# A change to a kernel

A Trainium2 kernel in Tile for eight cores. Each change is traced through the code before it is run; then its result is given, and at the end why.

## The inputs

From the reference program:

~~~python
kernel_name = 'mk_flamingo_gated_d1_seqx_r8_45d129'
~~~

The reference program's inputs, by name, type and shape, before any split over the cores:

~~~text
x: bfloat16 [2, 256, 256]
ctx_512: bfloat16 [2, 512, 64]
g_xattn: bfloat16 [1]
g_ffn: bfloat16 [1]
L0_xattn_Wq: bfloat16 [2048, 256]
L0_xattn_w_kc_q: bfloat16 [16, 128, 192]
L0_xattn_w_kc_kv: bfloat16 [16, 128, 64]
L0_xattn_W_qr: bfloat16 [16, 192, 64]
L0_xattn_W_kr: bfloat16 [16, 64, 64]
L0_xattn_Wo: bfloat16 [256, 2048]
L0_ffn_gate_w: bfloat16 [64, 256]
L0_ffn_gu_w: bfloat16 [64, 128, 256]
L0_ffn_dp_w: bfloat16 [64, 256, 64]
L0_ffn_sh_gate_w: bfloat16 [64, 256]
L0_ffn_sh_up_w: bfloat16 [64, 256]
L0_ffn_sh_down_w: bfloat16 [256, 64]
L0_ffn_sh_gate1_w: bfloat16 [1, 256]
~~~

## The kernel

This version passes the check below.

~~~python
import numpy as np
from concourse import mybir
from concourse.masks import make_identity
AF = mybir.ActivationFunctionType
ALU = mybir.AluOpType
AX = mybir.AxisListType
BF = mybir.dt.bfloat16
F32 = mybir.dt.float32
ALL = ("core_a", "core_b", "hbm")
def input_shard_spec():
    return {
        "x": ("core_a", ("core_b", "hbm"), None),
        "ctx_512": ("core_a", None, None),
        "L0_xattn_Wq": (ALL, None),
        "L0_xattn_w_kc_q": (ALL, None, None),
        "L0_xattn_w_kc_kv": (ALL, None, None),
        "L0_xattn_W_qr": (ALL, None, None),
        "L0_xattn_W_kr": (ALL, None, None),
        "L0_xattn_Wo": (None, ALL),
        "L0_ffn_gu_w": (ALL, None, None),
        "L0_ffn_dp_w": (ALL, None, None),
    }
def rope_table():
    d = np.arange(0, 64, 2, dtype=np.float32)
    inv = 1.0 / 10000.0 ** (d / 64)
    t = np.arange(512, dtype=np.float32)
    fr = t[:, None] * inv[None, :].astype(np.float32)
    sin = np.repeat(np.sin(fr), 2, axis=-1)
    cos = np.repeat(np.cos(fr), 2, axis=-1)
    sin[:, :32] *= -1.0
    tab = np.stack([cos.reshape(128, 4, 64), sin.reshape(128, 4, 64)], axis=1)
    return np.ascontiguousarray(tab.astype(np.float32)).reshape(128, 512)
ENG = mybir.EngineType
def kernel(tc, ins, outs):
    nc = tc.nc
    tab_d = nc.inline_tensor(rope_table(), name="rope_tab")
    with tc.sbuf_pool(name="sb", bufs=1) as sb, tc.psum_pool(name="ps", bufs=1) as ps:
        with tc.manual_schedule(engines={ENG.PE, ENG.DVE, ENG.Activation, ENG.Pool, ENG.SP}):
            body(tc, nc, ins, outs[0], tab_d, sb, ps)
def body(tc, nc, ins, out, tab_d, sb, ps):
    V, A, G, T = nc.vector, nc.scalar, nc.gpsimd, nc.tensor
    mm = T.matmul
    def S(shape, dt, name):
        return sb.tile(shape, dt, name=name)
    cnt = [0]
    def P(tag, shape=(128, 512), dt=F32):
        cnt[0] += 1
        return ps.tile(list(shape), dt, tag=tag, bufs=2, name=f"p{tag}{cnt[0]}")
    x_own = S([64, 256], BF, "x_own")
    ctx = S([128, 4, 64], BF, "ctx")
    tab = S([128, 2, 4, 64], F32, "tab")
    wq = S([128, 2, 256], BF, "wq")
    wkq = S([128, 2, 192], BF, "wkq")
    wkv = S([128, 2, 64], BF, "wkv")
    wqr = S([96, 2, 2, 64], BF, "wqr")
    wkr = S([64, 2, 64], BF, "wkr")
    wo = S([128, 2, 256], BF, "wo")
    s1 = S([128, 256], BF, "s1")
    s2 = S([65, 256], BF, "s2")
    shd = S([128, 2, 64], BF, "shd")
    gw = S([128, 4, 256], BF, "gw")
    uw = S([128, 4, 256], BF, "uw")
    dpw = S([128, 2, 8, 64], BF, "dpw")
    gx = S([128, 2], BF, "gx")
    D1, D2 = nc.sync.dma_start, nc.scalar.dma_start
    D1(out=x_own[:], in_=ins["x"][0])
    D2(out=wkq[:], in_=ins["L0_xattn_w_kc_q"][:].rearrange("h k q -> k h q"))
    D1(out=wq[:], in_=ins["L0_xattn_Wq"][:].rearrange("(h k) d -> k h d", h=2))
    D2(out=wqr[:], in_=ins["L0_xattn_W_qr"][:].rearrange("h (c p) r -> p h c r", c=2))
    A.preload_act_table_set("natural_log_exp_and_others")
    D1(out=ctx[:], in_=ins["ctx_512"][0].rearrange("(p j) d -> p j d", j=4))
    D1(out=wkr[:], in_=ins["L0_xattn_W_kr"][:].rearrange("h d r -> d h r"))
    D1(out=tab[:].rearrange("p a j d -> p (a j d)"), in_=tab_d[:])
    D1(out=wo[:], in_=ins["L0_xattn_Wo"][:].rearrange("(c n) k -> n c k", c=2))
    D1(out=gx[:, 0:1], in_=ins["g_xattn"][:].unsqueeze(0).to_broadcast([128, 1]))
    D1(out=gx[:, 1:2], in_=ins["g_ffn"][:].unsqueeze(0).to_broadcast([128, 1]))
    D1(out=wkv[:], in_=ins["L0_xattn_w_kc_kv"][:].rearrange("h k d -> k h d"))
    gs = ins["L0_ffn_gu_w"][:].rearrange("(q e) i d -> e i q d", e=2)
    for e2 in range(2):
        D1(out=gw[64 * e2:64 * e2 + 64], in_=gs[e2, 0:64])
    for e2 in range(2):
        D1(out=uw[64 * e2:64 * e2 + 64], in_=gs[e2, 64:128])
    for c in range(2):
        D1(out=dpw[:, c], in_=ins["L0_ffn_dp_w"][:, 128 * c:128 * c + 128, :].rearrange("e p i -> p e i"))
    D1(out=s1[0:64, :], in_=ins["L0_ffn_gate_w"][:])
    D1(out=s1[64:128, :], in_=ins["L0_ffn_sh_gate_w"][:])
    D1(out=s2[0:64, :], in_=ins["L0_ffn_sh_up_w"][:])
    D1(out=s2[64:65, :], in_=ins["L0_ffn_sh_gate1_w"][:])
    D1(out=shd[:], in_=ins["L0_ffn_sh_down_w"][:].rearrange("(c p) i -> p c i", c=2))
    ident = S([128, 128], BF, "ident")
    ident2 = S([128, 64], BF, "ident2")
    sel = S([128, 4, 128], BF, "sel")
    selt = S([128, 4, 64], BF, "selt")
    eps = S([128, 1], F32, "eps")
    wtr = S([128, 8, 64], BF, "wtr")
    q0 = S([128, 8, 64], BF, "q0")
    q1 = S([128, 8, 64], BF, "q1")
    ka0 = S([128, 4, 128], BF, "ka0")
    ka1 = S([128, 4, 128], BF, "ka1")
    kv = S([128, 4, 132], BF, "kv")
    dum = S([128, 512], BF, "dum")
    xnT_all = S([128, 8, 2, 64], BF, "xnT_all")
    o_all = S([128, 8, 256], BF, "o_all")
    xn1T_all = S([128, 8, 2, 64], BF, "xn1T_all")
    rec = S([128, 4, 256], BF, "rec")
    fin_all = S([64, 8, 256], BF, "fin_all")
    V.memset(dum[:], 0.0)
    V.memset(eps[:], 1e-5)
    make_identity(nc, ident[:])
    V.memset(q0[64:128], 0.0)
    V.memset(q1[0:64], 0.0)
    pd = P("D")
    for i in range(10):
        mm(pd[:], dum[:, 0:128], dum[:], start=True, stop=True)
    def ln_stats(src, nm):
        st = S([64, 6], F32, nm + "st")
        ag = S([64, 2], F32, nm + "ag")
        lv = S([64, 2], F32, nm + "lv")
        V.bn_stats(st[:], src)
        V.bn_aggr(ag[:], st[:])
        A.activation(lv[:, 0:1], ag[:, 1:2], AF.Ln, bias=eps[0:64])
        A.activation(lv[:, 1:2], lv[:, 0:1], AF.Exp, scale=-0.5)
        xc = S([64, 256], BF, nm + "xc")
        V.tensor_scalar(xc[:], src, ag[:, 0:1], None, op0=ALU.subtract)
        dg = S([64, 64], BF, nm + "dg")
        V.tensor_scalar(dg[:], ident[0:64, 0:64], lv[:, 1:2], None, op0=ALU.mult)
        return xc, dg
    def ln_T(xc, dg, nm):
        pt = P("C", (128, 2, 64))
        for c in range(2):
            mm(pt[:, c], xc[:, 128 * c:128 * c + 128], dg[:], start=True, stop=True)
        xT = S([128, 2, 64], BF, nm + "xT")
        return pt, xT
    with tc.collective(
        replica_groups=[list(range(8))],
        shared_outs=[xnT_all[:], o_all[:], xn1T_all[:], rec[:], fin_all[:], q0[0:64], q1[64:128], wtr[0:8]],
        sems=9,
    ) as cc:
        sems = cc.sems
        bc = cc.remote_dma_broadcast_einops
        G.memset(wtr[:], 0.0)
        G.memset(ka0[64:128], 1.0)
        G.memset(ka1[0:64], 1.0)
        G.memset(kv[:, :, 128:129], 1.0)
        xc, dg = ln_stats(x_own[:], "l1")
        t1 = S([96, 2, 2, 256], BF, "t1")
        pus = []
        for u, tag in enumerate("AABB"):
            h, c = u // 2, u % 2
            pu = P(tag, (96, 256))
            mm(pu[:], wkq[:, h, 96 * c:96 * c + 96], wq[:, h, :], start=True, stop=True)
            pus.append(pu)
        V.tensor_copy(t1[:, 0, 0], pus[0][:])
        A.copy(t1[:, 0, 1], pus[1][:])
        pt, xT = ln_T(xc, dg, "l1")
        V.tensor_copy(xT[:], pt[:])
        bc(xnT_all[:], xT[:], remote_sem=sems[0], repeat="R p c t -> S p R c t")
        V.tensor_copy(t1[:, 1, 0], pus[2][:])
        A.copy(t1[:, 1, 1], pus[3][:])
        pk = P("C", (64, 2, 64), BF)
        for h in range(2):
            T.transpose(pk[:, h], wkr[:, h, :], ident[0:64, 0:64])
        p2 = [P("A", (64, 256)), P("B", (64, 256))]
        t2 = S([64, 2, 256], BF, "t2")
        for h in range(2):
            for c in range(2):
                mm(p2[h][:], wqr[:, h, c, :], t1[:, h, c, :], start=(c == 0), stop=(c == 1))
        wkrT = S([64, 2, 64], BF, "wkrT")
        A.copy(wkrT[:], pk[:])
        V.tensor_copy(t2[:, 0], p2[0][:])
        A.copy(t2[:, 1], p2[1][:])
        p3 = P("D", (128, 2, 2, 64))
        mh = S([128, 2, 128], BF, "mh")
        for h in range(2):
            for c in range(2):
                mm(p3[:, c, h], t2[:, h, 128 * c:128 * c + 128], wkrT[:, h, :], start=True, stop=True)
        A.copy(mh[:].rearrange("p c (h k) -> p c h k", h=2), p3[:])
        r1 = S([128, 4, 64], F32, "r1")
        r2 = S([128, 4, 64], F32, "r2")
        V.tensor_tensor(r1[:], ctx[:], tab[:, 0], op=ALU.mult)
        V.tensor_tensor(r2[:, :, 0:32], ctx[:, :, 32:64], tab[:, 1, :, 0:32], op=ALU.mult)
        V.tensor_tensor(r2[:, :, 32:64], ctx[:, :, 0:32], tab[:, 1, :, 32:64], op=ALU.mult)
        V.tensor_tensor(kv[:, :, 0:64], r1[:], r2[:], op=ALU.add)
        V.tensor_copy(kv[:, :, 64:128], kv[:, :, 0:64])
        cc.wait_inc(sems[0], 16, acquire=[xnT_all[:]])
        pqs = [P("A", (128, 4, 64)), P("B", (128, 4, 64))]
        for k in range(2):
            for c in range(2):
                mm(pqs[k][:], mh[:, c, :], xnT_all[:, 4 * k:4 * k + 4, c, :], start=(c == 0), stop=(c == 1))
        qs = S([128, 8, 64], BF, "qs")
        V.tensor_copy(qs[:, 0:4], pqs[0][:])
        A.copy(qs[:, 4:8], pqs[1][:])
        bc(q0[0:64], qs[0:64], remote_sem=sems[1], rearrange="R p S t -> S p R t")
        bc(q1[64:128], qs[64:128], remote_sem=sems[2], rearrange="R p S t -> S p R t")
        pkv = [P("C", (128, 4, 128), BF), P("D", (128, 4, 128), BF)]
        for j in range(4):
            T.transpose(pkv[0][:, j], kv[:, j, 0:128], ident[:])
        for j in range(4):
            T.transpose(pkv[1][:, j], kv[:, j, 0:128], ident[:])
        V.tensor_copy(ka0[0:64], pkv[0][0:64])
        A.copy(ka1[64:128], pkv[1][64:128])
        ga = S([128, 8], F32, "ga")
        A.activation(ga[:, 0:2], gx[:], AF.Abs)
        A.activation(ga[:, 2:4], ga[:, 0:2], AF.Exp, scale=-2.0)
        A.activation(ga[:, 4:6], gx[:], AF.Sign)
        tg = S([128, 4], F32, "tg")
        V.tensor_scalar(tg[:, 0:2], ga[:, 2:4], -1.0, 1.0, op0=ALU.mult, op1=ALU.add)
        V.tensor_scalar(tg[:, 2:4], ga[:, 2:4], 1.0, None, op0=ALU.add)
        V.reciprocal(tg[:, 2:4], tg[:, 2:4])
        V.tensor_tensor(tg[:, 0:2], tg[:, 0:2], tg[:, 2:4], op=ALU.mult)
        V.tensor_tensor(tg[:, 0:2], tg[:, 0:2], ga[:, 4:6], op=ALU.mult)
        po = P("A", (128, 2, 2, 128), BF)
        for h in range(2):
            for c in range(2):
                T.transpose(po[:, h, c], wo[:, c, 128 * h:128 * h + 128], ident[:])
        woT = S([128, 2, 256], BF, "woT")
        V.tensor_copy(woT[:], po[:].rearrange("p h c n -> p h (c n)"))
        po2 = P("B", (128, 256))
        for h in range(2):
            mm(po2[64 * h:64 * h + 64, :], wkv[:, h, :], woT[:, h, :], start=True, stop=True)
        osb = S([128, 256], BF, "osb")
        A.activation(osb[:], po2[:], AF.Copy, scale=tg[:, 0:1])
        bc(o_all[:], osb[:], remote_sem=sems[3], repeat="R p f -> S p R f")
        V.tensor_tensor(ident2[:], ident[:, 0:64], ident[:, 64:128], op=ALU.add)
        gT = S([128, 4, 2, 128], BF, "gT")
        uT = S([128, 4, 2, 128], BF, "uT")
        dT = S([128, 4, 2, 128], BF, "dT")
        ws = S([128, 2, 193], BF, "ws")
        shdT = S([64, 2, 128], BF, "shdT")
        def prep_gu(src, dst, pp, tag, eng):
            pw = P(tag, (128, 2, 2, 128), BF)
            for p in range(2):
                for c in range(2):
                    T.transpose(pw[:, p, c], src[:, 2 * pp + p, 128 * c:128 * c + 128], ident[:])
            eng(dst[:, 2 * pp:2 * pp + 2], pw[:])
        def prep_d(c, tag, eng):
            pw = P(tag, (128, 4, 128), BF)
            for p in range(4):
                T.transpose(pw[:, p], dpw[:, c, 2 * p:2 * p + 2, :].rearrange("p e i -> p (e i)"), ident[:])
            eng(dT[:, :, c, :], pw[:])
        def prep_s(c, tag, eng):
            pw = P(tag, (128, 2, 128), BF)
            T.transpose(pw[:, 0], s1[:, 128 * c:128 * c + 128], ident[:])
            T.transpose(pw[:, 1, 0:65], s2[:, 128 * c:128 * c + 128], ident[0:65, 0:65])
            eng(ws[:, c], pw[:].rearrange("p a b -> p (a b)")[:, 0:193])
        def prep_sh(tag, eng):
            pw = P(tag, (64, 2, 128), BF)
            for c in range(2):
                T.transpose(pw[:, c], shd[:, c, :], ident[:])
            eng(shdT[:], pw[:])
        prep_gu(gw, gT, 0, "C", V.tensor_copy)
        prep_gu(gw, gT, 1, "D", A.copy)
        prep_gu(uw, uT, 0, "C", V.tensor_copy)
        cc.wait_inc(sems[1], 16, acquire=[q0[0:64]])
        cc.wait_inc(sems[2], 16, acquire=[q1[64:128]])
        nm = S([128, 8], F32, "nm")
        ctxn = S([128, 4, 2, 64], BF, "ctxn")
        ctxT = S([128, 4, 128], BF, "ctxT")
        ex = S([128, 4, 2, 4, 128], BF, "ex")
        px = P("D", (64, 256))
        mm(px[:], ident[0:64, 0:64], x_own[:], start=True, stop=False)
        def scores(r):
            pa = P("A")
            mm(pa[64:128], q0[:, r, :], ka0[:].rearrange("p j l -> p (j l)"), start=True, stop=True)
            mm(pa[0:64], q1[:, r, :], ka1[:].rearrange("p j l -> p (j l)"), start=True, stop=True)
            V.tensor_reduce(nm[:, r:r + 1], pa[:], axis=AX.X, op=ALU.max, negate=True)
        def diag(g):
            rs = slice(2 * g, 2 * g + 2)
            V.tensor_tensor(q0[64:128, rs], ident2[64:128].unsqueeze(1).to_broadcast([64, 2, 64]),
                            nm[64:128, rs].unsqueeze(2).to_broadcast([64, 2, 64]), op=ALU.mult)
            G.tensor_tensor(q1[0:64, rs], ident2[0:64].unsqueeze(1).to_broadcast([64, 2, 64]),
                            nm[0:64, rs].unsqueeze(2).to_broadcast([64, 2, 64]), op=ALU.mult)
        def expo(g):
            for h, (q, ka) in enumerate(((q0, ka0), (q1, ka1))):
                pb = P("B", (128, 4, 128))
                for j in range(4):
                    mm(pb[:, j], ka[:, j, :], q[:, 2 * g:2 * g + 2, :].rearrange("p r t -> p (r t)"), start=True, stop=True)
                A.activation(ex[:, g, h], pb[:], AF.Exp)
        pcs = {}
        def pv(g):
            pc = P("C", (128, 2, 65))
            pcs[g] = pc
            for h in range(2):
                for j in range(4):
                    mm(pc[:, h], ex[:, g, h, j, :], kv[:, j, 64:129], start=(j == 0), stop=(j == 3))
        def norm(g):
            pc = pcs[g]
            ri = S([128, 2], F32, f"ri{g}")
            V.reciprocal(ri[:], pc[:, :, 64])
            V.tensor_tensor(ctxn[:, g], pc[:, :, 0:64], ri[:].unsqueeze(2).to_broadcast([128, 2, 64]), op=ALU.mult)
        def oproj(g):
            pct = P("C", (128, 128), BF)
            T.transpose(pct[:], ctxn[:, g].rearrange("p h d -> p (h d)"), ident[:])
            A.copy(ctxT[:, g], pct[:])
        def oproj2(g):
            for r in (2 * g, 2 * g + 1):
                mm(px[:], ctxT[:, g, 64 * (r % 2):64 * (r % 2) + 64], o_all[:, r, :], start=False, stop=(r == 7))
        scores(0)
        scores(1)
        prep_gu(uw, uT, 1, "C", A.copy)
        diag(0)
        scores(2)
        prep_d(0, "C", A.copy)
        expo(0)
        scores(3)
        diag(1)
        scores(4)
        prep_d(1, "C", A.copy)
        expo(1)
        pv(0)
        scores(5)
        diag(2)
        norm(0)
        scores(6)
        cc.wait_inc(sems[3], 16, acquire=[o_all[:]])
        oproj(0)
        expo(2)
        pv(1)
        scores(7)
        diag(3)
        norm(1)
        oproj2(0)
        oproj(1)
        expo(3)
        oproj2(1)
        pv(2)
        norm(2)
        oproj(2)
        prep_s(0, "A", A.copy)
        oproj2(2)
        pv(3)
        prep_s(1, "A", V.tensor_copy)
        prep_sh("A", A.copy)
        norm(3)
        oproj(3)
        oproj2(3)
        G.memset(sel[:], 0.0)
        for p in range(4):
            G.tensor_copy(
                sel[0:8, p, :].rearrange("p (e i) -> p e i", e=2),
                ident[0:8, 2 * p:2 * p + 2].unsqueeze(2).to_broadcast([8, 2, 64]),
            )
        i16 = S([128, 16], BF, "i16")
        xc2, dg2 = ln_stats(px[:], "l2")
        pt2, xn1T = ln_T(xc2, dg2, "l2")
        V.tensor_copy(xn1T[:], pt2[:])
        bc(xn1T_all[:], xn1T[:], remote_sem=sems[4], repeat="R p c t -> S p R c t")
        pr = P("C", (64, 193))
        for c in range(2):
            mm(pr[:], xn1T[:, c, :], ws[:, c, :], start=(c == 0), stop=(c == 1))
        nmx = S([64, 1], F32, "nmx")
        V.tensor_reduce(nmx[:], pr[:, 0:64], axis=AX.X, op=ALU.max, negate=True)
        le = S([64, 64], F32, "le")
        A.activation(le[:], pr[:, 0:64], AF.Exp, bias=nmx[:])
        A.preload_act_table_set("silu_and_others")
        t8 = S([64, 8], F32, "t8")
        V.max(t8[:], pr[:, 0:64])
        wu = S([64, 64], F32, "wu")
        wsum = S([64, 2], F32, "wsum")
        V.scalar_tensor_tensor(wu[:], pr[:, 0:64], t8[:, 7:8], le[:], op0=ALU.is_ge, op1=ALU.mult, accum_out=wsum[:, 0:1])
        V.reciprocal(wsum[:, 1:2], wsum[:, 0:1])
        wn = S([64, 64], BF, "wn")
        V.tensor_scalar(wn[:], wu[:], wsum[:, 1:2], tg[0:64, 1:2], op0=ALU.mult, op1=ALU.mult)
        pwt = P("D", (64, 64), BF)
        T.transpose(pwt[:], wn[:], ident[0:64, 0:64])
        wts = S([64, 64], BF, "wts")
        V.tensor_copy(wts[:], pwt[:])
        bc(wtr[0:8], wts[:], remote_sem=sems[5], rearrange="R (S e) t -> S e R t", sizes={"S": 8})
        x1 = S([64, 256], F32, "x1")
        V.tensor_copy(x1[:], px[:])
        V.tensor_copy(i16[:], ident[:, 0:16])
        for k in range(1, 8):
            V.tensor_tensor(i16[:], i16[:], ident[:, 16 * k:16 * k + 16], op=ALU.add)
        G.memset(selt[:], 0.0)
        for t in range(4):
            G.tensor_copy(selt[:, t, 16 * t:16 * t + 16], i16[:])
        cc.wait_inc(sems[4], 16, acquire=[xn1T_all[:]])
        def xcols(c, t):
            return xn1T_all[:, :, c, 16 * t:16 * t + 16]
        pds = {}
        its, iws, sgs, pus, wbs, pgs = {}, {}, {}, {}, {}, {}
        def gate(p):
            pg = P("A", (128, 4, 8, 16))
            xv = xn1T_all[:].rearrange("p r c (t i) -> p c t r i", t=4)
            for c in range(2):
                mm(pg[:], gT[:, p, c, :], xv[:, c], start=(c == 0), stop=(c == 1))
            sg = S([128, 512], BF, f"sg{p}")
            A.activation(sg[:], pg[:].rearrange("p t r i -> p (t r i)"), AF.Silu)
            sgs[p] = sg
        def up(p):
            pu = P("B", (128, 4, 8, 16))
            xv = xn1T_all[:].rearrange("p r c (t i) -> p c t r i", t=4)
            for c in range(2):
                mm(pu[:], uT[:, p, c, :], xv[:, c], start=(c == 0), stop=(c == 1))
            it = S([128, 512], BF, f"it{p}")
            V.tensor_tensor(it[:], pu[:].rearrange("p t r i -> p (t r i)"), sgs[p][:], op=ALU.mult)
            its[p] = it
        def wgt(p):
            pwb = P("C", (128, 4, 8, 16))
            mm(pwb[:], sel[:, p, :], wtr[:].rearrange("p r (t i) -> p t r i", t=4), start=True, stop=True)
            wb = S([128, 512], BF, f"wb{p}")
            A.copy(wb[:], pwb[:].rearrange("p t r i -> p (t r i)"))
            iw = S([128, 512], BF, f"iw{p}")
            V.tensor_tensor(iw[:], its[p][:], wb[:], op=ALU.mult)
            iws[p] = iw
        def down(p):
            for k in range(2):
                if p == 0:
                    pds[k] = P("D", (128, 2, 256))
                for t2_ in range(2):
                    t = 2 * k + t2_
                    mm(pds[k][:, t2_], iws[p][:, 128 * t:128 * t + 128], dT[:, p].rearrange("p c n -> p (c n)"),
                       start=(p == 0 and t2_ == 0), stop=(p == 3 and t2_ == 1))
        gate(0)
        up(0)
        gate(1)
        up(1)
        cc.wait_inc(sems[5], 16, acquire=[wtr[0:8]])
        wgt(0)
        gate(2)
        up(2)
        wgt(1)
        gate(3)
        up(3)
        down(0)
        wgt(2)
        down(1)
        wgt(3)
        down(2)
        down(3)
        part = S([128, 4, 256], BF, "part")
        V.tensor_copy(part[:, 0:2], pds[0][:])
        A.copy(part[:, 2:4], pds[1][:])
        bc(rec[:, 0:2], part[:, 0:2], remote_sem=sems[6], rearrange="R (S i) t f -> S (R i) t f", sizes={"S": 8})
        bc(rec[:, 2:4], part[:, 2:4], remote_sem=sems[7], rearrange="R (S i) t f -> S (R i) t f", sizes={"S": 8})
        shs = S([64, 64], BF, "shs")
        A.activation(shs[:], pr[:, 64:128], AF.Silu)
        sm = S([64, 3], F32, "sm")
        A.activation(sm[:, 0:1], pr[:, 192:193], AF.Tanh, scale=0.5)
        shi = S([64, 64], BF, "shi")
        V.tensor_tensor(shi[:], pr[:, 128:192], shs[:], op=ALU.mult)
        psi = P("A", (64, 64), BF)
        T.transpose(psi[:], shi[:], ident[0:64, 0:64])
        shiT = S([64, 64], BF, "shiT")
        V.tensor_copy(shiT[:], psi[:])
        psh = P("B", (64, 256))
        mm(psh[:], shiT[:], shdT[:].rearrange("p c n -> p (c n)"), start=True, stop=True)
        V.tensor_scalar(sm[:, 1:2], sm[:, 0:1], 0.5, 0.5, op0=ALU.mult, op1=ALU.add)
        V.tensor_scalar(sm[:, 2:3], sm[:, 1:2], tg[0:64, 1:2], None, op0=ALU.mult)
        base = S([64, 256], F32, "base")
        V.scalar_tensor_tensor(base[:], psh[:], sm[:, 2:3], x1[:], op0=ALU.mult, op1=ALU.add)
        fin = S([64, 256], BF, "fin")
        pf = P("A", (64, 256))
        for k in range(2):
            cc.wait_inc(sems[6 + k], 16, acquire=[rec[:, 2 * k:2 * k + 2]])
            for t in (2 * k, 2 * k + 1):
                mm(pf[:], selt[:, t, :], rec[:, t, :], start=(t == 0), stop=(t == 3))
        V.tensor_tensor(fin[:], pf[:], base[:], op=ALU.add)
        bc(fin_all[:], fin[:], remote_sem=sems[8], repeat="R p f -> S p R f")
        cc.wait_inc(sems[8], 16, acquire=[fin_all[:]])
    nc.sync.dma_start(out=out[:, :, :].rearrange("b (r t) d -> t (b r) d", t=64), in_=fin_all[:])
~~~

## The check

Each version is built for the chip and then run in the instruction-level simulator with its race detector on. The run must end, and the outputs must be finite and agree with the reference within bounds. A version can fail by a data race, a semaphore race, a deadlock, NaN or inf, wrong values, a read of memory that it has not written, or a refusal by the build. The simulator fills memory that was never written with NaN and refuses most reads of bytes that still belong to an earlier tile. Tile gives a tile its slot at its first write; tiles of one tag take their slots in the order in which the code first writes them, while other ready work may be reordered; a deadlock over slots is found when the kernel is built.

## Change 1, to the kernel above

~~~diff
--- before.py
+++ after.py
@@ -25,11 +25,10 @@
     inv = 1.0 / 10000.0 ** (d / 64)
     t = np.arange(512, dtype=np.float32)
     fr = t[:, None] * inv[None, :].astype(np.float32)
-    sin = np.repeat(np.sin(fr), 2, axis=-1)
-    cos = np.repeat(np.cos(fr), 2, axis=-1)
-    sin[:, :32] *= -1.0
-    tab = np.stack([cos.reshape(128, 4, 64), sin.reshape(128, 4, 64)], axis=1)
-    return np.ascontiguousarray(tab.astype(np.float32)).reshape(128, 512)
+    sin, cos = np.sin(fr), np.cos(fr)
+    sin[:, :16] *= -1.0
+    tab = np.stack([cos.reshape(128, 4, 32), sin.reshape(128, 4, 32)], axis=1)
+    return np.ascontiguousarray(tab.astype(np.float32)).reshape(128, 256)
 ENG = mybir.EngineType
 def kernel(tc, ins, outs):
     nc = tc.nc
@@ -43,12 +42,12 @@
     def S(shape, dt, name):
         return sb.tile(shape, dt, name=name)
     cnt = [0]
-    def P(tag, shape=(128, 512), dt=F32):
+    def P(bank, shape=(128, 512), dt=F32):
         cnt[0] += 1
-        return ps.tile(list(shape), dt, tag=tag, bufs=2, name=f"p{tag}{cnt[0]}")
-    x_own = S([64, 256], BF, "x_own")
+        return ps.tile(list(shape), dt, tag=f"b{bank}", bufs=1, name=f"p{bank}_{cnt[0]}")
+    x_own = S([64, 260], BF, "x_own")
     ctx = S([128, 4, 64], BF, "ctx")
-    tab = S([128, 2, 4, 64], F32, "tab")
+    tab = S([128, 2, 4, 32], F32, "tab")
     wq = S([128, 2, 256], BF, "wq")
     wkq = S([128, 2, 192], BF, "wkq")
     wkv = S([128, 2, 64], BF, "wkv")
@@ -63,18 +62,18 @@
     dpw = S([128, 2, 8, 64], BF, "dpw")
     gx = S([128, 2], BF, "gx")
     D1, D2 = nc.sync.dma_start, nc.scalar.dma_start
-    D1(out=x_own[:], in_=ins["x"][0])
+    A.preload_act_table_set("natural_log_exp_and_others")
+    D1(out=x_own[:, 0:256], in_=ins["x"][0])
+    D2(out=wqr[:], in_=ins["L0_xattn_W_qr"][:].rearrange("h (c p) r -> p h c r", c=2))
+    D1(out=wkr[:], in_=ins["L0_xattn_W_kr"][:].rearrange("h d r -> d h r"))
     D2(out=wkq[:], in_=ins["L0_xattn_w_kc_q"][:].rearrange("h k q -> k h q"))
     D1(out=wq[:], in_=ins["L0_xattn_Wq"][:].rearrange("(h k) d -> k h d", h=2))
-    D2(out=wqr[:], in_=ins["L0_xattn_W_qr"][:].rearrange("h (c p) r -> p h c r", c=2))
-    A.preload_act_table_set("natural_log_exp_and_others")
-    D1(out=ctx[:], in_=ins["ctx_512"][0].rearrange("(p j) d -> p j d", j=4))
-    D1(out=wkr[:], in_=ins["L0_xattn_W_kr"][:].rearrange("h d r -> d h r"))
+    D2(out=ctx[:], in_=ins["ctx_512"][0].rearrange("(p j) d -> p j d", j=4))
     D1(out=tab[:].rearrange("p a j d -> p (a j d)"), in_=tab_d[:])
     D1(out=wo[:], in_=ins["L0_xattn_Wo"][:].rearrange("(c n) k -> n c k", c=2))
+    D1(out=wkv[:], in_=ins["L0_xattn_w_kc_kv"][:].rearrange("h k d -> k h d"))
     D1(out=gx[:, 0:1], in_=ins["g_xattn"][:].unsqueeze(0).to_broadcast([128, 1]))
     D1(out=gx[:, 1:2], in_=ins["g_ffn"][:].unsqueeze(0).to_broadcast([128, 1]))
-    D1(out=wkv[:], in_=ins["L0_xattn_w_kc_kv"][:].rearrange("h k d -> k h d"))
     gs = ins["L0_ffn_gu_w"][:].rearrange("(q e) i d -> e i q d", e=2)
     for e2 in range(2):
         D1(out=gw[64 * e2:64 * e2 + 64], in_=gs[e2, 0:64])
@@ -89,8 +88,10 @@
     D1(out=shd[:], in_=ins["L0_ffn_sh_down_w"][:].rearrange("(c p) i -> p c i", c=2))
     ident = S([128, 128], BF, "ident")
     ident2 = S([128, 64], BF, "ident2")
+    ones = S([128, 128], BF, "ones")
     sel = S([128, 4, 128], BF, "sel")
     selt = S([128, 4, 64], BF, "selt")
+    i16 = S([128, 16], BF, "i16")
     eps = S([128, 1], F32, "eps")
     wtr = S([128, 8, 64], BF, "wtr")
     q0 = S([128, 8, 64], BF, "q0")
@@ -100,37 +101,18 @@
     kv = S([128, 4, 132], BF, "kv")
     dum = S([128, 512], BF, "dum")
     xnT_all = S([128, 8, 2, 64], BF, "xnT_all")
-    o_all = S([128, 8, 256], BF, "o_all")
+    o_all = S([128, 8, 260], BF, "o_all")
     xn1T_all = S([128, 8, 2, 64], BF, "xn1T_all")
     rec = S([128, 4, 256], BF, "rec")
     fin_all = S([64, 8, 256], BF, "fin_all")
     V.memset(dum[:], 0.0)
     V.memset(eps[:], 1e-5)
+    V.memset(x_own[:, 256:260], 0.0)
     make_identity(nc, ident[:])
-    V.memset(q0[64:128], 0.0)
-    V.memset(q1[0:64], 0.0)
-    pd = P("D")
-    for i in range(10):
-        mm(pd[:], dum[:, 0:128], dum[:], start=True, stop=True)
-    def ln_stats(src, nm):
-        st = S([64, 6], F32, nm + "st")
-        ag = S([64, 2], F32, nm + "ag")
-        lv = S([64, 2], F32, nm + "lv")
-        V.bn_stats(st[:], src)
-        V.bn_aggr(ag[:], st[:])
-        A.activation(lv[:, 0:1], ag[:, 1:2], AF.Ln, bias=eps[0:64])
-        A.activation(lv[:, 1:2], lv[:, 0:1], AF.Exp, scale=-0.5)
-        xc = S([64, 256], BF, nm + "xc")
-        V.tensor_scalar(xc[:], src, ag[:, 0:1], None, op0=ALU.subtract)
-        dg = S([64, 64], BF, nm + "dg")
-        V.tensor_scalar(dg[:], ident[0:64, 0:64], lv[:, 1:2], None, op0=ALU.mult)
-        return xc, dg
-    def ln_T(xc, dg, nm):
-        pt = P("C", (128, 2, 64))
-        for c in range(2):
-            mm(pt[:, c], xc[:, 128 * c:128 * c + 128], dg[:], start=True, stop=True)
-        xT = S([128, 2, 64], BF, nm + "xT")
-        return pt, xT
+    def dummy(n, cols=512, bank=7):
+        pd = P(bank)
+        for _ in range(n):
+            mm(pd[:, 0:cols], dum[:, 0:128], dum[:, 0:cols], start=True, stop=True)
     with tc.collective(
         replica_groups=[list(range(8))],
         shared_outs=[xnT_all[:], o_all[:], xn1T_all[:], rec[:], fin_all[:], q0[0:64], q1[64:128], wtr[0:8]],
@@ -138,52 +120,76 @@
     ) as cc:
         sems = cc.sems
         bc = cc.remote_dma_broadcast_einops
-        G.memset(wtr[:], 0.0)
         G.memset(ka0[64:128], 1.0)
         G.memset(ka1[0:64], 1.0)
         G.memset(kv[:, :, 128:129], 1.0)
-        xc, dg = ln_stats(x_own[:], "l1")
-        t1 = S([96, 2, 2, 256], BF, "t1")
-        pus = []
-        for u, tag in enumerate("AABB"):
-            h, c = u // 2, u % 2
-            pu = P(tag, (96, 256))
-            mm(pu[:], wkq[:, h, 96 * c:96 * c + 96], wq[:, h, :], start=True, stop=True)
-            pus.append(pu)
-        V.tensor_copy(t1[:, 0, 0], pus[0][:])
-        A.copy(t1[:, 0, 1], pus[1][:])
-        pt, xT = ln_T(xc, dg, "l1")
+        G.memset(ones[:], 1.0 / 256)
+        G.memset(wtr[:], 0.0)
+        dummy(6)
+        st = S([64, 6], F32, "st")
+        ag = S([64, 2], F32, "ag")
+        lv = S([64, 2], F32, "lv")
+        V.bn_stats(st[:], x_own[:, 0:256])
+        V.bn_aggr(ag[:], st[:])
+        A.activation(lv[:, 0:1], ag[:, 1:2], AF.Ln, bias=eps[0:64])
+        A.activation(lv[:, 1:2], lv[:, 0:1], AF.Exp, scale=-0.5)
+        xc = S([64, 256], BF, "xc")
+        V.tensor_scalar(xc[:], x_own[:, 0:256], ag[:, 0:1], None, op0=ALU.subtract)
+        dg = S([64, 64], BF, "dg")
+        V.tensor_scalar(dg[:], ident[0:64, 0:64], lv[:, 1:2], None, op0=ALU.mult)
+        pt = P(6, (128, 2, 64))
+        for c in range(2):
+            mm(pt[:, c], xc[:, 128 * c:128 * c + 128], dg[:], start=True, stop=True)
+        xT = S([128, 2, 64], BF, "xT")
         V.tensor_copy(xT[:], pt[:])
         bc(xnT_all[:], xT[:], remote_sem=sems[0], repeat="R p c t -> S p R c t")
-        V.tensor_copy(t1[:, 1, 0], pus[2][:])
-        A.copy(t1[:, 1, 1], pus[3][:])
-        pk = P("C", (64, 2, 64), BF)
-        for h in range(2):
-            T.transpose(pk[:, h], wkr[:, h, :], ident[0:64, 0:64])
-        p2 = [P("A", (64, 256)), P("B", (64, 256))]
-        t2 = S([64, 2, 256], BF, "t2")
-        for h in range(2):
-            for c in range(2):
-                mm(p2[h][:], wqr[:, h, c, :], t1[:, h, c, :], start=(c == 0), stop=(c == 1))
-        wkrT = S([64, 2, 64], BF, "wkrT")
-        A.copy(wkrT[:], pk[:])
-        V.tensor_copy(t2[:, 0], p2[0][:])
-        A.copy(t2[:, 1], p2[1][:])
-        p3 = P("D", (128, 2, 2, 64))
+        G.tensor_tensor(i16[:], ident[:, 0:16], ident[:, 16:32], op=ALU.add)
+        for k in range(2, 8):
+            G.tensor_tensor(i16[:], i16[:], ident[:, 16 * k:16 * k + 16], op=ALU.add)
+        G.memset(selt[:], 0.0)
+        for t in range(4):
+            G.tensor_copy(selt[:, t, 16 * t:16 * t + 16], i16[:])
+        wT = S([64, 512], BF, "wT")
+        pw = P(2, (64, 512), BF)
+        for h in range(2):
+            for c in range(2):
+                T.transpose(pw[:, 192 * h + 96 * c:192 * h + 96 * c + 96], wqr[:, h, c, :], ident[0:96, 0:96])
+        for h in range(2):
+            T.transpose(pw[:, 384 + 64 * h:448 + 64 * h], wkr[:, h, :], ident[0:64, 0:64])
+        V.tensor_copy(wT[:], pw[:])
+        t1 = S([96, 2, 2, 256], BF, "t1")
+        p1 = [P(0, (96, 2, 256)), P(1, (96, 2, 256))]
+        for h in range(2):
+            for c in range(2):
+                mm(p1[h][:, c], wkq[:, h, 96 * c:96 * c + 96], wq[:, h, :], start=True, stop=True)
+        p2 = P(3, (96, 2, 2, 64))
+        for h in range(2):
+            for c in range(2):
+                mm(p2[:, h, c], wT[:, 192 * h + 96 * c:192 * h + 96 * c + 96], wT[:, 384 + 64 * h:448 + 64 * h], start=True, stop=True)
+        bcw = S([96, 2, 2, 64], BF, "bcw")
+        V.tensor_copy(t1[:, 0], p1[0][:])
+        A.copy(bcw[:], p2[:])
+        A.copy(t1[:, 1], p1[1][:])
+        p3 = P(4, (128, 2, 2, 64))
         mh = S([128, 2, 128], BF, "mh")
         for h in range(2):
             for c in range(2):
-                mm(p3[:, c, h], t2[:, h, 128 * c:128 * c + 128], wkrT[:, h, :], start=True, stop=True)
+                for k in range(2):
+                    mm(p3[:, c, h], t1[:, h, k, 128 * c:128 * c + 128], bcw[:, h, k, :], start=(k == 0), stop=(k == 1))
         A.copy(mh[:].rearrange("p c (h k) -> p c h k", h=2), p3[:])
         r1 = S([128, 4, 64], F32, "r1")
         r2 = S([128, 4, 64], F32, "r2")
-        V.tensor_tensor(r1[:], ctx[:], tab[:, 0], op=ALU.mult)
-        V.tensor_tensor(r2[:, :, 0:32], ctx[:, :, 32:64], tab[:, 1, :, 0:32], op=ALU.mult)
-        V.tensor_tensor(r2[:, :, 32:64], ctx[:, :, 0:32], tab[:, 1, :, 32:64], op=ALU.mult)
+        def pairs(ap):
+            return ap.rearrange("p j (a b) -> p j a b", b=2)
+        def dup(ap, n):
+            return ap.unsqueeze(3).to_broadcast([128, 4, n, 2])
+        V.tensor_tensor(pairs(r1[:]), pairs(ctx[:]), dup(tab[:, 0], 32), op=ALU.mult)
+        V.tensor_tensor(pairs(r2[:, :, 0:32]), pairs(ctx[:, :, 32:64]), dup(tab[:, 1, :, 0:16], 16), op=ALU.mult)
+        V.tensor_tensor(pairs(r2[:, :, 32:64]), pairs(ctx[:, :, 0:32]), dup(tab[:, 1, :, 16:32], 16), op=ALU.mult)
         V.tensor_tensor(kv[:, :, 0:64], r1[:], r2[:], op=ALU.add)
         V.tensor_copy(kv[:, :, 64:128], kv[:, :, 0:64])
         cc.wait_inc(sems[0], 16, acquire=[xnT_all[:]])
-        pqs = [P("A", (128, 4, 64)), P("B", (128, 4, 64))]
+        pqs = [P(0, (128, 4, 64)), P(1, (128, 4, 64))]
         for k in range(2):
             for c in range(2):
                 mm(pqs[k][:], mh[:, c, :], xnT_all[:, 4 * k:4 * k + 4, c, :], start=(c == 0), stop=(c == 1))
@@ -192,93 +198,91 @@
         A.copy(qs[:, 4:8], pqs[1][:])
         bc(q0[0:64], qs[0:64], remote_sem=sems[1], rearrange="R p S t -> S p R t")
         bc(q1[64:128], qs[64:128], remote_sem=sems[2], rearrange="R p S t -> S p R t")
-        pkv = [P("C", (128, 4, 128), BF), P("D", (128, 4, 128), BF)]
-        for j in range(4):
-            T.transpose(pkv[0][:, j], kv[:, j, 0:128], ident[:])
-        for j in range(4):
-            T.transpose(pkv[1][:, j], kv[:, j, 0:128], ident[:])
+        pkv = [P(2, (128, 4, 128), BF), P(3, (128, 4, 128), BF)]
+        for i in range(2):
+            for j in range(4):
+                T.transpose(pkv[i][:, j], kv[:, j, 0:128], ident[:])
         V.tensor_copy(ka0[0:64], pkv[0][0:64])
         A.copy(ka1[64:128], pkv[1][64:128])
         ga = S([128, 8], F32, "ga")
+        tg = S([128, 4], F32, "tg")
         A.activation(ga[:, 0:2], gx[:], AF.Abs)
         A.activation(ga[:, 2:4], ga[:, 0:2], AF.Exp, scale=-2.0)
         A.activation(ga[:, 4:6], gx[:], AF.Sign)
-        tg = S([128, 4], F32, "tg")
-        V.tensor_scalar(tg[:, 0:2], ga[:, 2:4], -1.0, 1.0, op0=ALU.mult, op1=ALU.add)
-        V.tensor_scalar(tg[:, 2:4], ga[:, 2:4], 1.0, None, op0=ALU.add)
-        V.reciprocal(tg[:, 2:4], tg[:, 2:4])
-        V.tensor_tensor(tg[:, 0:2], tg[:, 0:2], tg[:, 2:4], op=ALU.mult)
-        V.tensor_tensor(tg[:, 0:2], tg[:, 0:2], ga[:, 4:6], op=ALU.mult)
-        po = P("A", (128, 2, 2, 128), BF)
+        po = P(5, (128, 2, 2, 128), BF)
         for h in range(2):
             for c in range(2):
                 T.transpose(po[:, h, c], wo[:, c, 128 * h:128 * h + 128], ident[:])
         woT = S([128, 2, 256], BF, "woT")
         V.tensor_copy(woT[:], po[:].rearrange("p h c n -> p h (c n)"))
-        po2 = P("B", (128, 256))
+        po2 = P(6, (128, 256))
         for h in range(2):
             mm(po2[64 * h:64 * h + 64, :], wkv[:, h, :], woT[:, h, :], start=True, stop=True)
-        osb = S([128, 256], BF, "osb")
-        A.activation(osb[:], po2[:], AF.Copy, scale=tg[:, 0:1])
-        bc(o_all[:], osb[:], remote_sem=sems[3], repeat="R p f -> S p R f")
+        V.tensor_scalar(tg[:, 0:2], ga[:, 2:4], -1.0, 1.0, op0=ALU.mult, op1=ALU.add)
+        V.tensor_scalar(tg[:, 2:4], ga[:, 2:4], 1.0, None, op0=ALU.add)
         V.tensor_tensor(ident2[:], ident[:, 0:64], ident[:, 64:128], op=ALU.add)
+        V.reciprocal(tg[:, 2:4], tg[:, 2:4])
         gT = S([128, 4, 2, 128], BF, "gT")
         uT = S([128, 4, 2, 128], BF, "uT")
         dT = S([128, 4, 2, 128], BF, "dT")
         ws = S([128, 2, 193], BF, "ws")
         shdT = S([64, 2, 128], BF, "shdT")
-        def prep_gu(src, dst, pp, tag, eng):
-            pw = P(tag, (128, 2, 2, 128), BF)
+        def prep_gu(src, dst, pp, bank, eng):
+            pw = P(bank, (128, 2, 2, 128), BF)
             for p in range(2):
                 for c in range(2):
                     T.transpose(pw[:, p, c], src[:, 2 * pp + p, 128 * c:128 * c + 128], ident[:])
             eng(dst[:, 2 * pp:2 * pp + 2], pw[:])
-        def prep_d(c, tag, eng):
-            pw = P(tag, (128, 4, 128), BF)
+        def prep_d(c, bank, eng):
+            pw = P(bank, (128, 4, 128), BF)
             for p in range(4):
                 T.transpose(pw[:, p], dpw[:, c, 2 * p:2 * p + 2, :].rearrange("p e i -> p (e i)"), ident[:])
             eng(dT[:, :, c, :], pw[:])
-        def prep_s(c, tag, eng):
-            pw = P(tag, (128, 2, 128), BF)
+        def prep_s(c, bank, eng):
+            pw = P(bank, (128, 2, 128), BF)
             T.transpose(pw[:, 0], s1[:, 128 * c:128 * c + 128], ident[:])
             T.transpose(pw[:, 1, 0:65], s2[:, 128 * c:128 * c + 128], ident[0:65, 0:65])
             eng(ws[:, c], pw[:].rearrange("p a b -> p (a b)")[:, 0:193])
-        def prep_sh(tag, eng):
-            pw = P(tag, (64, 2, 128), BF)
+        def prep_sh(bank, eng):
+            pw = P(bank, (64, 2, 128), BF)
             for c in range(2):
                 T.transpose(pw[:, c], shd[:, c, :], ident[:])
             eng(shdT[:], pw[:])
-        prep_gu(gw, gT, 0, "C", V.tensor_copy)
-        prep_gu(gw, gT, 1, "D", A.copy)
-        prep_gu(uw, uT, 0, "C", V.tensor_copy)
+        ost = S([128, 6], F32, "ost")
+        oag = S([128, 2], F32, "oag")
+        omt = S([128, 2], F32, "omt")
+        osb = S([128, 260], BF, "osb")
+        V.memset(osb[:, 256:260], 0.0)
+        V.tensor_tensor(tg[:, 0:2], tg[:, 0:2], tg[:, 2:4], op=ALU.mult)
+        V.bn_stats(ost[:], po2[:])
+        V.tensor_tensor(tg[:, 0:2], tg[:, 0:2], ga[:, 4:6], op=ALU.mult)
+        V.bn_aggr(oag[:], ost[:])
         cc.wait_inc(sems[1], 16, acquire=[q0[0:64]])
         cc.wait_inc(sems[2], 16, acquire=[q1[64:128]])
         nm = S([128, 8], F32, "nm")
         ctxn = S([128, 4, 2, 64], BF, "ctxn")
         ctxT = S([128, 4, 128], BF, "ctxT")
         ex = S([128, 4, 2, 4, 128], BF, "ex")
-        px = P("D", (64, 256))
-        mm(px[:], ident[0:64, 0:64], x_own[:], start=True, stop=False)
         def scores(r):
-            pa = P("A")
-            mm(pa[64:128], q0[:, r, :], ka0[:].rearrange("p j l -> p (j l)"), start=True, stop=True)
-            mm(pa[0:64], q1[:, r, :], ka1[:].rearrange("p j l -> p (j l)"), start=True, stop=True)
+            pa = P(r % 3)
+            mm(pa[64:128], q0[0:64, r, :], ka0[0:64].rearrange("p j l -> p (j l)"), start=True, stop=True)
+            mm(pa[0:64], q1[64:128, r, :], ka1[64:128].rearrange("p j l -> p (j l)"), start=True, stop=True)
             V.tensor_reduce(nm[:, r:r + 1], pa[:], axis=AX.X, op=ALU.max, negate=True)
         def diag(g):
             rs = slice(2 * g, 2 * g + 2)
-            V.tensor_tensor(q0[64:128, rs], ident2[64:128].unsqueeze(1).to_broadcast([64, 2, 64]),
-                            nm[64:128, rs].unsqueeze(2).to_broadcast([64, 2, 64]), op=ALU.mult)
+            for r in (2 * g, 2 * g + 1):
+                A.activation(q0[64:128, r], ident2[64:128], AF.Copy, scale=nm[64:128, r:r + 1])
             G.tensor_tensor(q1[0:64, rs], ident2[0:64].unsqueeze(1).to_broadcast([64, 2, 64]),
                             nm[0:64, rs].unsqueeze(2).to_broadcast([64, 2, 64]), op=ALU.mult)
         def expo(g):
             for h, (q, ka) in enumerate(((q0, ka0), (q1, ka1))):
-                pb = P("B", (128, 4, 128))
+                pb = P(3 + h, (128, 4, 128))
                 for j in range(4):
                     mm(pb[:, j], ka[:, j, :], q[:, 2 * g:2 * g + 2, :].rearrange("p r t -> p (r t)"), start=True, stop=True)
                 A.activation(ex[:, g, h], pb[:], AF.Exp)
         pcs = {}
         def pv(g):
-            pc = P("C", (128, 2, 65))
+            pc = P(5, (128, 2, 65))
             pcs[g] = pc
             for h in range(2):
                 for j in range(4):
@@ -288,64 +292,86 @@
             ri = S([128, 2], F32, f"ri{g}")
             V.reciprocal(ri[:], pc[:, :, 64])
             V.tensor_tensor(ctxn[:, g], pc[:, :, 0:64], ri[:].unsqueeze(2).to_broadcast([128, 2, 64]), op=ALU.mult)
-        def oproj(g):
-            pct = P("C", (128, 128), BF)
+        def oproj(g, eng=None):
+            pct = P(6, (128, 128), BF)
             T.transpose(pct[:], ctxn[:, g].rearrange("p h d -> p (h d)"), ident[:])
-            A.copy(ctxT[:, g], pct[:])
+            (eng or A.copy)(ctxT[:, g], pct[:])
+        pxT = None
+        def cols(r):
+            return ctxT[:, r // 2, 64 * (r % 2):64 * (r % 2) + 64]
         def oproj2(g):
             for r in (2 * g, 2 * g + 1):
-                mm(px[:], ctxT[:, g, 64 * (r % 2):64 * (r % 2) + 64], o_all[:, r, :], start=False, stop=(r == 7))
+                for c in range(2):
+                    mm(pxT[:, c], o_all[:, r, 128 * c:128 * c + 128], cols(r), start=False, stop=(r == 7 and c == 1))
         scores(0)
         scores(1)
-        prep_gu(uw, uT, 1, "C", A.copy)
+        A.activation(omt[:, 0:1], oag[:, 0:1], AF.Copy, scale=tg[:, 0:1])
+        A.activation(omt[:, 1:2], omt[:, 0:1], AF.Copy, scale=-1.0)
+        A.activation(osb[:, 0:256], po2[:], AF.Identity, scale=tg[:, 0:1], bias=omt[:, 1:2])
+        A.copy(osb[:, 256:257], omt[:, 0:1])
+        bc(o_all[:], osb[:], remote_sem=sems[3], repeat="R p f -> S p R f")
+        prep_gu(gw, gT, 0, 5, A.copy)
+        scores(2)
         diag(0)
-        scores(2)
-        prep_d(0, "C", A.copy)
+        pxT = P(7, (128, 2, 64))
+        for c in range(2):
+            mm(pxT[:, c], xc[:, 128 * c:128 * c + 128], ident[0:64, 0:64], start=(c == 0), stop=False)
         expo(0)
         scores(3)
         diag(1)
         scores(4)
-        prep_d(1, "C", A.copy)
         expo(1)
         pv(0)
         scores(5)
+        norm(0)
         diag(2)
-        norm(0)
         scores(6)
         cc.wait_inc(sems[3], 16, acquire=[o_all[:]])
-        oproj(0)
         expo(2)
         pv(1)
         scores(7)
+        norm(1)
+        oproj(0)
         diag(3)
-        norm(1)
+        oproj(1)
         oproj2(0)
-        oproj(1)
         expo(3)
+        pv(2)
+        prep_s(0, 0, V.tensor_copy)
+        norm(2)
+        prep_s(1, 1, V.tensor_copy)
         oproj2(1)
-        pv(2)
-        norm(2)
-        oproj(2)
-        prep_s(0, "A", A.copy)
+        oproj(2, V.tensor_copy)
+        prep_sh(2, V.tensor_copy)
+        pv(3)
         oproj2(2)
-        pv(3)
-        prep_s(1, "A", V.tensor_copy)
-        prep_sh("A", A.copy)
         norm(3)
-        oproj(3)
+        prep_gu(gw, gT, 1, 0, A.copy)
+        prep_gu(uw, uT, 0, 1, A.copy)
+        oproj(3, V.tensor_copy)
         oproj2(3)
+        sq = S([128, 2, 64], BF, "sq")
+        A.activation(sq[:], pxT[:], AF.Square)
+        pvr = P(5, (128, 64))
+        for c in range(2):
+            mm(pvr[:], ones[:], sq[:, c], start=(c == 0), stop=(c == 1))
+        lv2 = S([128, 2, 64], F32, "lv2")
+        A.activation(lv2[:, 0], pvr[:], AF.Ln, bias=eps[:])
+        A.activation(lv2[:, 1], lv2[:, 0], AF.Exp, scale=-0.5)
+        xn1T = S([128, 2, 64], BF, "xn1T")
+        V.tensor_tensor(xn1T[:], pxT[:], lv2[:, 1].unsqueeze(1).to_broadcast([128, 2, 64]), op=ALU.mult)
+        bc(xn1T_all[:], xn1T[:], remote_sem=sems[4], repeat="R p c t -> S p R c t")
         G.memset(sel[:], 0.0)
         for p in range(4):
             G.tensor_copy(
                 sel[0:8, p, :].rearrange("p (e i) -> p e i", e=2),
                 ident[0:8, 2 * p:2 * p + 2].unsqueeze(2).to_broadcast([8, 2, 64]),
             )
-        i16 = S([128, 16], BF, "i16")
-        xc2, dg2 = ln_stats(px[:], "l2")
-        pt2, xn1T = ln_T(xc2, dg2, "l2")
-        V.tensor_copy(xn1T[:], pt2[:])
-        bc(xn1T_all[:], xn1T[:], remote_sem=sems[4], repeat="R p c t -> S p R c t")
-        pr = P("C", (64, 193))
+        px = P(6, (64, 257))
+        mm(px[:], ident[0:64, 0:64], x_own[:, 0:257], start=True, stop=False)
+        for r in range(4):
+            mm(px[:], cols(r), o_all[:, r, 0:257], start=False, stop=False)
+        pr = P(5, (64, 193))
         for c in range(2):
             mm(pr[:], xn1T[:, c, :], ws[:, c, :], start=(c == 0), stop=(c == 1))
         nmx = S([64, 1], F32, "nmx")
@@ -361,96 +387,88 @@
         V.reciprocal(wsum[:, 1:2], wsum[:, 0:1])
         wn = S([64, 64], BF, "wn")
         V.tensor_scalar(wn[:], wu[:], wsum[:, 1:2], tg[0:64, 1:2], op0=ALU.mult, op1=ALU.mult)
-        pwt = P("D", (64, 64), BF)
+        for r in range(4, 8):
+            mm(px[:], cols(r), o_all[:, r, 0:257], start=False, stop=(r == 7))
+        prep_gu(uw, uT, 1, 1, V.tensor_copy)
+        pwt = P(0, (64, 64), BF)
         T.transpose(pwt[:], wn[:], ident[0:64, 0:64])
         wts = S([64, 64], BF, "wts")
         V.tensor_copy(wts[:], pwt[:])
         bc(wtr[0:8], wts[:], remote_sem=sems[5], rearrange="R (S e) t -> S e R t", sizes={"S": 8})
+        prep_d(0, 3, V.tensor_copy)
+        xm = S([64, 1], F32, "xm")
+        V.tensor_copy(xm[:], px[:, 256:257])
         x1 = S([64, 256], F32, "x1")
-        V.tensor_copy(x1[:], px[:])
-        V.tensor_copy(i16[:], ident[:, 0:16])
-        for k in range(1, 8):
-            V.tensor_tensor(i16[:], i16[:], ident[:, 16 * k:16 * k + 16], op=ALU.add)
-        G.memset(selt[:], 0.0)
-        for t in range(4):
-            G.tensor_copy(selt[:, t, 16 * t:16 * t + 16], i16[:])
+        V.tensor_scalar(x1[:], px[:, 0:256], xm[:], None, op0=ALU.add)
         cc.wait_inc(sems[4], 16, acquire=[xn1T_all[:]])
-        def xcols(c, t):
-            return xn1T_all[:, :, c, 16 * t:16 * t + 16]
-        pds = {}
-        its, iws, sgs, pus, wbs, pgs = {}, {}, {}, {}, {}, {}
-        def gate(p):
-            pg = P("A", (128, 4, 8, 16))
-            xv = xn1T_all[:].rearrange("p r c (t i) -> p c t r i", t=4)
+        xv = xn1T_all[:].rearrange("p r c (t i) -> p c t r i", t=4)
+        wv = wtr[:].rearrange("p r (t i) -> p t r i", t=4)
+        pds = [P(6, (128, 2, 256)), P(7, (128, 2, 256))]
+        its, iws, sgs = {}, {}, {}
+        def gate(p, bank):
+            pg = P(bank, (128, 4, 8, 16))
             for c in range(2):
                 mm(pg[:], gT[:, p, c, :], xv[:, c], start=(c == 0), stop=(c == 1))
-            sg = S([128, 512], BF, f"sg{p}")
-            A.activation(sg[:], pg[:].rearrange("p t r i -> p (t r i)"), AF.Silu)
-            sgs[p] = sg
-        def up(p):
-            pu = P("B", (128, 4, 8, 16))
-            xv = xn1T_all[:].rearrange("p r c (t i) -> p c t r i", t=4)
+            sgs[p] = S([128, 512], BF, f"sg{p}")
+            A.activation(sgs[p][:], pg[:].rearrange("p t r i -> p (t r i)"), AF.Silu)
+        def up(p, bank):
+            pu = P(bank, (128, 4, 8, 16))
             for c in range(2):
                 mm(pu[:], uT[:, p, c, :], xv[:, c], start=(c == 0), stop=(c == 1))
-            it = S([128, 512], BF, f"it{p}")
-            V.tensor_tensor(it[:], pu[:].rearrange("p t r i -> p (t r i)"), sgs[p][:], op=ALU.mult)
-            its[p] = it
-        def wgt(p):
-            pwb = P("C", (128, 4, 8, 16))
-            mm(pwb[:], sel[:, p, :], wtr[:].rearrange("p r (t i) -> p t r i", t=4), start=True, stop=True)
+            its[p] = S([128, 512], BF, f"it{p}")
+            V.tensor_tensor(its[p][:], pu[:].rearrange("p t r i -> p (t r i)"), sgs[p][:], op=ALU.mult)
+        def wgt(p, bank):
+            pwb = P(bank, (128, 4, 8, 16))
+            mm(pwb[:], sel[:, p, :], wv, start=True, stop=True)
             wb = S([128, 512], BF, f"wb{p}")
             A.copy(wb[:], pwb[:].rearrange("p t r i -> p (t r i)"))
-            iw = S([128, 512], BF, f"iw{p}")
-            V.tensor_tensor(iw[:], its[p][:], wb[:], op=ALU.mult)
-            iws[p] = iw
+            iws[p] = S([128, 512], BF, f"iw{p}")
+            V.tensor_tensor(iws[p][:], its[p][:], wb[:], op=ALU.mult)
         def down(p):
-            for k in range(2):
-                if p == 0:
-                    pds[k] = P("D", (128, 2, 256))
-                for t2_ in range(2):
-                    t = 2 * k + t2_
-                    mm(pds[k][:, t2_], iws[p][:, 128 * t:128 * t + 128], dT[:, p].rearrange("p c n -> p (c n)"),
-                       start=(p == 0 and t2_ == 0), stop=(p == 3 and t2_ == 1))
-        gate(0)
-        up(0)
-        gate(1)
-        up(1)
+            for t in range(4):
+                mm(pds[t // 2][:, t % 2], iws[p][:, 128 * t:128 * t + 128], dT[:, p].rearrange("p c n -> p (c n)"),
+                   start=(p == 0 and t % 2 == 0), stop=(p == 3 and t % 2 == 1))
+        gate(0, 0)
+        up(0, 1)
+        gate(1, 2)
+        shs = S([64, 64], BF, "shs")
+        A.activation(shs[:], pr[:, 64:128], AF.Silu)
+        sm = S([64, 3], F32, "sm")
+        A.activation(sm[:, 0:1], pr[:, 192:193], AF.Tanh, scale=0.5)
+        up(1, 4)
+        shi = S([64, 64], BF, "shi")
+        V.tensor_tensor(shi[:], pr[:, 128:192], shs[:], op=ALU.mult)
+        prep_d(1, 3, A.copy)
         cc.wait_inc(sems[5], 16, acquire=[wtr[0:8]])
-        wgt(0)
-        gate(2)
-        up(2)
-        wgt(1)
-        gate(3)
-        up(3)
+        wgt(0, 0)
+        gate(2, 2)
+        up(2, 1)
+        wgt(1, 3)
+        gate(3, 0)
+        up(3, 4)
         down(0)
-        wgt(2)
+        wgt(2, 2)
         down(1)
-        wgt(3)
+        wgt(3, 3)
         down(2)
+        psi = P(5, (64, 64), BF)
+        T.transpose(psi[:], shi[:], ident[0:64, 0:64])
+        shiT = S([64, 64], BF, "shiT")
+        V.tensor_copy(shiT[:], psi[:])
         down(3)
         part = S([128, 4, 256], BF, "part")
         V.tensor_copy(part[:, 0:2], pds[0][:])
         A.copy(part[:, 2:4], pds[1][:])
         bc(rec[:, 0:2], part[:, 0:2], remote_sem=sems[6], rearrange="R (S i) t f -> S (R i) t f", sizes={"S": 8})
         bc(rec[:, 2:4], part[:, 2:4], remote_sem=sems[7], rearrange="R (S i) t f -> S (R i) t f", sizes={"S": 8})
-        shs = S([64, 64], BF, "shs")
-        A.activation(shs[:], pr[:, 64:128], AF.Silu)
-        sm = S([64, 3], F32, "sm")
-        A.activation(sm[:, 0:1], pr[:, 192:193], AF.Tanh, scale=0.5)
-        shi = S([64, 64], BF, "shi")
-        V.tensor_tensor(shi[:], pr[:, 128:192], shs[:], op=ALU.mult)
-        psi = P("A", (64, 64), BF)
-        T.transpose(psi[:], shi[:], ident[0:64, 0:64])
-        shiT = S([64, 64], BF, "shiT")
-        V.tensor_copy(shiT[:], psi[:])
-        psh = P("B", (64, 256))
+        psh = P(5, (64, 256))
         mm(psh[:], shiT[:], shdT[:].rearrange("p c n -> p (c n)"), start=True, stop=True)
         V.tensor_scalar(sm[:, 1:2], sm[:, 0:1], 0.5, 0.5, op0=ALU.mult, op1=ALU.add)
         V.tensor_scalar(sm[:, 2:3], sm[:, 1:2], tg[0:64, 1:2], None, op0=ALU.mult)
         base = S([64, 256], F32, "base")
         V.scalar_tensor_tensor(base[:], psh[:], sm[:, 2:3], x1[:], op0=ALU.mult, op1=ALU.add)
         fin = S([64, 256], BF, "fin")
-        pf = P("A", (64, 256))
+        pf = P(0, (64, 256))
         for k in range(2):
             cc.wait_inc(sems[6 + k], 16, acquire=[rec[:, 2 * k:2 * k + 2]])
             for t in (2 * k, 2 * k + 1):
~~~

### Trace

1. The hunks, in order.
 - `rope_table` emits 32 distinct frequencies; the table is 128x256 and `tab` is `[128,2,4,32]`.
 - `P(bank,...)` uses tags `b0`..`b7` with `bufs=1`; before there were four tags of two.
 - `x_own` and `o_all` become 260 wide.
 - DMA issue order changes, and `ctx` moves to the scalar queue.
 - New `ones`; `i16` and `selt` move early onto Pool; the zero memsets of `q0[64:128]` and `q1[0:64]` go.
 - The weight chain becomes `wT`, `p1`, `p2`, `bcw`, `p3`.
 - RoPE uses `pairs`/`dup`.
 - `osb` gets centered, with its mean in column 256.
 - `scores` contracts over 64 partitions; half of `diag` moves to ScalarE.
 - `pxT` (bank 7) holds the transposed residual, `px` (bank 6) the plain one.
 - The second LN uses `sq`, `ones`, `pvr`.
 - The expert phase gets explicit banks; shared-expert steps move earlier.

2. RoPE values. The old table had column d equal to frequency d//2, with sine negated for d<32. The new one stores frequency a once and negates a<16. `dup(tab[:, 0], 32)` has shape `[128,4,32,2]` against `pairs(ctx[:])`, so d=2a+b reads frequency a. For d in 32..63 the slice `16:32` supplies a=16..31. Each operand has at most three free dimensions, which suits a three-pattern `tensor_tensor`. The values are the same.

3. Weight chain. `pw[:, 192h+96c : +96]` is `wqr[:,h,c,:]` transposed, `[64 r, 96]`; columns 384..511 hold `wkr` transposed, `[64 r, 64 d]`. All 512 columns over 64 partitions are written before `V.tensor_copy(wT[:], pw[:])`. `p2[:,h,c]` is 96x64, and `p3[:,c,h]` sums `t1[:,h,k]` transposed times `bcw[:,h,k]` over k. That is the old product re-associated. Each k pair finishes before the next `start`, so cleared bits hurt no open sum. `p1[h]` is 2x256 fp32, exactly 2 KiB.

4. Removed memsets: does anything read `q0[64:128]` unwritten? `scores` now reads only `q0[0:64]` and `q1[64:128]`. `expo(g)` reads all 128 partitions for r=2g and 2g+1, and `diag(g)` precedes it: r=0,1 for g=0, and r=6,7 for g=3. `ident2` partition 64+i has its one at column i, so `scale=nm[64:128, r:r+1]` gives the same diagonal as before. Each byte is written first.

5. Slots, banks 0 to 2. `scores` runs banks 0,1,2,0,1,2,0,1. `scores(3)` needs the reduce of `scores(0)`, which is earlier on VectorE. Then bank 0 takes `prep_s(0)`, `prep_gu(gw,1)`, `pwt`, `gate(0)`, `wgt(0)`, `gate(3)`, `pf`; each predecessor's reader is issued earlier on its engine. Bank 1 takes `prep_s(1)`, two `uw` preparations, `up(0)`, `up(2)`. Bank 2 takes `prep_sh`, `gate(1)`, `gate(2)`, `wgt(2)`.

6. Slots, banks 3 to 7.
 - Bank 3: `p2`, `pkv[1]`, head 0 of `expo`, `prep_d` twice, `wgt(1)`, `wgt(3)`. Bank 4: `p3`, head 1, `up(1)`, `up(3)`.
 - Bank 5: `po`, `prep_gu`, `pv(0..3)`, `pvr`, `pr`, `psi`, `psh`. Does `pr` lock out `psi`? Its last readers, `shs`, `sm` and `shi`, are issued before `psi`'s transpose and need no later PE work.
 - Bank 6: `pt`, `po2`, four `pct`, `px`, `pds[0]`. `pds[0]` is created early but first written in `down(0)`, after `x1` has read `px`.
 - Bank 7: dummy, `pxT`, `pds[1]`; `xn1T` is `pxT`'s last reader.
 No cycle appears.

7. The crossed middle stretch: VectorE runs `prep_s(0)`, norm(2), `prep_s(1)`, ctxT 2, `prep_sh`, norm(3). PE runs pv(2), both `prep_s`, `oproj2(1)`, transpose 2, `prep_sh`, pv(3). PE's transpose 2 waits for norm(2); VectorE before norm(2) needs only pv(2) and `prep_s(0)`, both earlier on PE. `pv(3)` needs the same norm. It moves forward.

8. Centering. `omt[:,1]` is minus tg times the row mean of `po2`, so `osb[:,0:256]` is tg times (po2 - mean); column 256 is tg times mean. `xc` is centered too, so `pxT` has zero mean over features, and `ones` at 1/256 turns squares into the variance on every partition. `px` starts from the uncentered `x_own`; column 256 starts at the zero memset and collects the mean, and `x1` adds it back. Columns 257..259 of `osb` are also memset before the broadcast.

9. Accumulation bits. `pxT` has `start=(c == 0)`; c=1 finds its columns clear and overwrites, as the Trainium skill's PSUM page says for a second region in one bank. The `oproj2` matmuls then add, with no other start in bank 7 before `down(0)`. `px` gets 257 fp32 columns, 1028 bytes, and the `pr` start between its halves is in bank 5.

10. Row tiles in `scores`. `pa[64:128]` now comes from rows 0-63, and `pa[0:64]` from rows 64-127, into one bank. Can these collide? The PSUM page carries AWS's warning that different row tiles must not access one bank at the same time, and measures the error for one bank × quadrant. Here the outputs are quadrants 2-3 and 0-1, and the column tiles also differ, so no byte or quadrant is shared. The measured condition is not met, though the vendor's wording is broader; this stays a residual risk. The reduce waits for both writes.

11. Engine legality. Pool touches only SBUF tiles (`ones`, `i16`, `selt`, `sel` and `q1` among them). VectorE reads one PSUM tensor per instruction: `pu` with `sgs`, `psh` with `x1`, `pxT` with `lv2`. Bf16 transposes into PSUM come from TensorE.

12. Collective. The `wtr` memset still precedes the first broadcast. `osb` completes before its `bc`; each of the nine semaphores keeps one broadcast and one wait for 16. `o_all` is acquired before `oproj2(0)`. All cores run the same order.

13. Tables. Square, Identity, Copy and Exp/Ln precede the silu preload or are fillers; no Exp or Ln follows it.

14. Weighing. Arithmetic, slots and first writes close. The riskiest access is the pair of row-tiled writes into `pa`; `pa[64:128]` and `pa[0:64]` lie in disjoint quadrants. The forecast is a pass, with a bank conflict as the main alternative.

Verdict before the run: it passes the check (chance of passing: 70 in 100).

### Result

The version passed the check.

## Why change 1 passed

A near version failed with a data race:

~~~text
concourse.bass_interp.WorkerRaceCondition: Worker process crashed during simulation: 1 (exit code 1), 2 (exit code 1), 3 (exit code 1), 4 (exit code 1), 6 (exit code 1), 8 (exit code 1)
Worker 1 raised bass_rust.RaceCondition: Multi-core race on wtr_148: prior op issued by core 0, current op issued by core 5 (detected on core 0)
WRITE(wtr_148) without proper synchronization with prior op WRITE(wtr_148) which is core 0 Pool instruction #28, but this WRITE is only synchronized with core 0 Pool instructions through #19.
Prior Instruction I-534 :  PL Memset out=[dt.bfloat16@wtr_148_set:[[512, 128], [1, 512]]] mode=Const constant=0  layer=timed_kernel
[cut]
~~~

From that version to this one:

~~~diff
--- before.py
+++ after.py
@@ -125,4 +125,5 @@
         G.memset(kv[:, :, 128:129], 1.0)
         G.memset(ones[:], 1.0 / 256)
+        G.memset(wtr[:], 0.0)
         dummy(6)
         st = S([64, 6], F32, "st")
@@ -361,5 +362,4 @@
         V.tensor_tensor(xn1T[:], pxT[:], lv2[:, 1].unsqueeze(1).to_broadcast([128, 2, 64]), op=ALU.mult)
         bc(xn1T_all[:], xn1T[:], remote_sem=sems[4], repeat="R p c t -> S p R c t")
-        G.memset(wtr[:], 0.0)
         G.memset(sel[:], 0.0)
         for p in range(4):
~~~

One place that is easy to break is `wtr`. Each core clears all 128 partitions, and peers later push routing weights into `wtr[0:8]`. The code's rule is that a peer may write only after a message from this core that follows its memset.

Here `G.memset(wtr[:], 0.0)` stands before `bc(xnT_all[:], ...)`. A peer's `wts` needs its `pr`, and so its `pxT`, which needs the scores, hence `q0`/`q1`, `xnT_all` and `o_all`. Its reads of these buffers, named in `acquire=`, wait for all eight senders' counts, 16 in all, so core 0's sends came first, after its memset.

The near version puts the memset after the `sems[4]` broadcast. No wait on `xn1T_all` comes before a peer's `wtr` push: `pr` reads the core's own `xn1T`, and `cc.wait_inc(sems[4], ...)`, which holds later accesses to `xn1T_all`, the first of them in `gate(0)`, comes after `bc(wtr[0:8], ...)`. The last message a push depends on is therefore `sems[3]`'s.

The message fits: core 5's write to `wtr_148` is synchronized with core 0's Pool only "through #19", while the memset is Pool "#28". It names the memset; core 5's write can only be the `wts` push, the one remote write to `wtr` in the code. By the code, a late memset could erase delivered weights. Not run on a chip.

The trace in hindsight. The forecast was right. Step 12 decided it with "The `wtr` memset still precedes the first broadcast", which is the protecting line, but it did not follow why a peer's push must come after that broadcast, nor that `sems[4]` would give no such order. Step 14 instead named the row-tiled writes into `pa` as riskiest; the near run points elsewhere. The result settles for the simulator the doubt of step 10 and the slot order of steps 5 to 7; step 10's wider vendor wording stays open on a chip. Step 13's word "fillers" holds for Copy and Identity, which the Trainium skill's page on ScalarE activation LUTs places in every set; the step leaves out Tanh, which follows the silu preload as it did before the change.

To carry over. When a change moves a local clear of a buffer that peers write, find the last message from this core that a peer's write depends on, and check that the clear comes before that send and that a wait or an explicit drain shows it complete by then. A broadcast whose count is awaited only after the peer's write gives no such order.
